# A change to a kernel

A Trainium2 kernel in raw Bass. Each change is traced through the code before it is run; then its result is given, and at the end why.

## The inputs

From the reference program:

~~~python
kernel_name = 'mk_macaron_d2_jaxref_r8_97e4b3'
~~~

The reference program's inputs, by name, type and shape:

~~~text
L0_attn_x: float32 [32, 256, 128]
L0_attn_time_decay: float32 [128]
L0_attn_time_mix_k: float32 [1, 1, 128]
L0_attn_time_mix_v: float32 [1, 1, 128]
L0_attn_time_mix_r: float32 [1, 1, 128]
L0_attn_Wk: float32 [128, 128]
L0_attn_Wv: float32 [128, 128]
L0_attn_Wr: float32 [128, 128]
L0_attn_Wo: float32 [128, 128]
L0_attn_ln_g: float32 [128]
L0_attn_ln_b: float32 [128]
L0_ffn_gate_w: float32 [128, 8]
L0_ffn_w1: float32 [8, 128, 512]
L0_ffn_w2: float32 [8, 512, 128]
L1_attn_Wq: float32 [128, 128]
L1_attn_Wk: float32 [128, 128]
L1_attn_Wv: float32 [128, 128]
L1_attn_Wo: float32 [128, 128]
L1_attn_Wig: float32 [128, 4]
L1_attn_big: float32 [4]
L1_attn_Wfg: float32 [128, 4]
L1_attn_bfg: float32 [4]
L1_attn_norm_w: float32 [4, 32]
L1_attn_Wdown: float32 [128, 128]
L1_ffn_w_gate: float32 [128, 8]
L1_ffn_w_g: float32 [8, 128, 176]
L1_ffn_w_u: float32 [8, 128, 176]
L1_ffn_w_d: float32 [8, 176, 128]
~~~

## The kernel

This version passes the check below. Parts that the changes do not touch are left out, as marked.

~~~python
import itertools
import math
from contextlib import ExitStack
import concourse.bass as bass
from concourse import mybir
F32 = mybir.dt.float32
F32R = mybir.dt.float32r
U32 = mybir.dt.uint32
I32 = mybir.dt.int32
BF16 = mybir.dt.bfloat16
ACT = mybir.ActivationFunctionType
ALU = mybir.AluOpType
AX = mybir.AxisListType
P = 128
B, T, C = 32, 256, 128
TP = T // P
# ... lines 17 to 32 left out
FB = 4
XC = B // FB
META, GATES, RS, ROW = C, C + 4, C + 6, C + 8
LAYERS = ("choice", "rwkv", "choice", "top2", "mlstm", "top2")
# ... lines 37 to 40 left out
def apart(eng, sem, value, passed):
    if not (isinstance(value, int) and value <= 0):
        eng.wait_ge(sem, value).then_inc(passed, 1)
def inside(b, n=B):
    return not isinstance(b, int) or 0 <= b < n
# ... lines 46 to 53 left out
class Layer:
    def stand(self, layer, run):
        self.layer, self.run, self.o = layer, run, run * B
        self.x0 = layer * B - self.o
        self.norm.layer, self.norm.o = layer, self.o
        self.ahead = layer > 0 and LAYERS[layer - 1] == "rwkv"
    def moments_next(self, dve, b, u):
        if self.has(b):
            self.sh.moments.moments_of(dve, self.layer + 1, b - self.o, u)
    def scale_next(self, pool, b, u):
        if self.has(b):
            self.sh.moments.scale(pool, self.layer + 1, b - self.o, u)
    def has(self, b):
        return not isinstance(b, int) or inside(b - self.o)
class Chain:
    def __init__(self, sem, per, base=0):
        self.sem, self.per, self.base = sem, per, base
    def begin(self, b):
        self.b, self.k = b, 0
    def link(self, eng, ins, passed=None):
        self.k += 1
        ins.then_inc(self.sem, 1)
        if passed is not None:
            apart(eng, self.sem, self.base + self.b * self.per + self.k, passed)
        else:
            eng.wait_ge(self.sem, self.base + self.b * self.per + self.k)
    def end(self):
        assert self.k == self.per, (self.k, self.per)
class Memory:
    def __init__(self, nc, base):
        self.nc, self.at, self.top = nc, base, 0
# ... lines 85 to 93 left out
class Shared:
    def __init__(self, nc, ctx, args, out):
# ... lines 96 to 98 left out
        self.rows = m.take("X", [P, NT, ROW])
        self.X = self.rows[:, :, 0:C]
        self.ident = m.take("ident", [P, P])
        self.mhalf = m.take("minus_half", [P, 16])
        self.mone = m.take("minus_one", [P, FB * TP])
# ... lines 104 to 111 left out
        self.x_loaded = [self.sem(f"x_loaded{c}") for c in range(XC)]
        self.consts = self.sem("consts_ready")
        self.passed = self.sem("passed")
        self.x_done = self.sem("x_done")
        self.gates_in = self.sem("gate_weights_in")
        self.weights_loaded, self.weights_hi, self.weights_lo = (self.sem(f"weights_{n}") for n in ("loaded", "hi_done", "lo_done"))
        self.layer_in, self.layer_setup = self.sem("layer_weights_in"), self.sem("layer_setup_steps")
        self.moments = Moments(self)
# ... lines 120 to 124 left out
    def constants(self, pool):
# ... lines 126 to 130 left out
        pool.iota(self.iota_i[:, :], [[1, T]], base=0, channel_multiplier=0).then_inc(self.consts, 1)
        pool.iota(self.iota_pi[:, :], [[P, TP]], base=0, channel_multiplier=1).then_inc(self.consts, 1)
        pool.wait_ge(self.consts, 6)
        pool.affine_select(out=self.ident[:, :], in_=self.ident[:, :], compare_op=ALU.not_equal, fill=1.0,
                           base=0, pattern=[[-1, P]], channel_multiplier=1).then_inc(self.consts, 1)
        pool.tensor_copy(self.iota_tok[:, :], self.iota_i[:, :]).then_inc(self.consts, 1)
        pool.tensor_copy(self.iota_part[:, :], self.iota_pi[:, :]).then_inc(self.consts, 1)
class Moments:
    def __init__(self, sh):
        mem, self.sh = sh.mem, sh
        self.st = mem.take("bnstats", [P, 2, FB * TP, 6])
        self.mv = mem.take("moments", [P, 2, FB * TP, 2])
        self.small = mem.take("rstd_steps", [P, 2, 4, FB * TP])
        self.nm = mem.take("negmean", [P, B, TP])
        self.rs = mem.take("rstd", [P, B, TP])
        self.stats, self.moments, self.scaled = sh.sem("stats_done"), sh.sem("moments_done"), sh.sem("scaled")
# ... lines 147 to 156 stand in the diff
        n = layer * B + b
        apart(dve, self.sh.x_done, n - B + 1, self.sh.passed)
        self.take(dve, n, 1, b, slice(0, TP), u)
    def stats_of(self, dve, layer, b, u):
        if inside(b):
            n = layer * B + b
            apart(dve, self.sh.x_done, n - B + 1, self.sh.passed)
            self.spread(dve, n, 1, b, slice(0, TP), u)
    def gather_of(self, dve, layer, b, u):
        if inside(b):
            self.gather(dve, layer * B + b, 1, slice(0, TP), u)
    def scale(self, pool, layer, b, u):
        if layer < len(LAYERS) and inside(b):
            self.rstd(pool, layer, b, 1, b, slice(0, TP), u)
    def moments_loaded(self, dve, layer, c, between):
        n = layer * B + FB * c
        if c == 0:
            dve.wait_ge(self.scaled, n)
        dve.wait_ge(self.sh.x_loaded[c], 32).then_inc(self.sh.x_done, FB)
        apart(dve, self.scaled, n - FB, self.sh.passed)
        for k in range(FB):
            between(FB * (c - 1) + k - 2)
            for t in range(TP * k, TP * k + TP):
                i = dve.bn_stats(self.st[:, c % 2, t, :], self.sh.X[:, TP * FB * c + t, :])
        i.then_inc(self.stats, FB)
        self.gather(dve, n, FB, slice(0, FB * TP), c % 2)
    def scale_loaded(self, pool, layer, c):
        self.rstd(pool, layer, c, FB, FB * c, slice(0, FB * TP), c % 2)
    def moments_first(self, dve):
        for c in range(XC):
            dve.wait_ge(self.sh.x_loaded[c], 16)
            self.take(dve, FB * c, FB, FB * c, slice(0, FB * TP), c % 2)
    def scale_first(self, pool):
        for c in range(XC):
            self.rstd(pool, 0, c, FB, FB * c, slice(0, FB * TP), c % 2)
# ... lines 192 to 194 left out
    def spread(self, dve, n, count, b, tiles, u):
        apart(dve, self.scaled, n - count, self.sh.passed)
        for t in range(tiles.stop):
            i = dve.bn_stats(self.st[:, u, t, :], self.sh.X[:, bass.ds(TP * b + t, 1), :])
        i.then_inc(self.stats, count)
    def gather(self, dve, n, count, tiles, u):
        apart(dve, self.stats, n + count, self.sh.passed)
        for t in range(tiles.stop):
            i = dve.bn_aggr(self.mv[:, u, t, :], self.st[:, u, t, :])
        i.then_inc(self.moments, count)
    def rstd(self, pool, layer, k, count, b, tiles, u):
        n, ch = layer * B + b, self.chains[layer]
        sm = self.small[:, u, :, tiles]
        flat = lambda t: t[:, bass.ds(b, count), :].rearrange("p a t -> p (a t)")
        half, one = self.sh.mhalf[:, tiles], self.sh.mone[:, tiles]
        ch.begin(k)
        apart(pool, self.moments, n + count, self.sh.passed)
# ... lines 212 to 224 stand in the diff
        i.then_inc(self.scaled, count)
class Normed:
    def __init__(self, sh, tag, mem):
        self.sh, self.layer, self.o = sh, 0, 0
        self.xn = mem.take(f"{tag}_xn", [P, 2, TP, C])
        self.centred, self.done = sh.sem(f"{tag}_xn_centred"), sh.sem(f"{tag}_xn_done")
    def both(self, b):
        m, at = self.sh.moments, bass.ds(b - self.o, 1)
        return (t[:, at, :].rearrange("p a t -> p (a t)") for t in (m.nm, m.rs))
    def gpsimd(self, pool, b, u, xn_free, other=0):
        apart(pool, self.sh.moments.scaled, self.layer * B + b - self.o + 1, self.sh.passed)
        xn_free()
        self.spread(pool, b, u, self.centred, self.done, other)
    def spread(self, pool, b, u, centred, done, other=0):
        nm, rs = (t.unsqueeze(2).to_broadcast([P, TP, C]) for t in self.both(b))
        xn = self.xn[:, u, :, :]
# ... lines 241 to 253 stand in the diff
    CONSTS = 9
    def __init__(self, sh, mem, runs):
        self.sh = sh
        nc = sh.nc
        self.upper = mem.take("rt_upper", [P, P], BF16)
        self.ones = mem.take("rt_ones", [P, P], BF16)
        self.desc = mem.take("rt_desc", [P, E])
        self.ones28 = mem.take("rt_ones28", [P, Top2.PAIRS])
        self.blank_row = mem.take("rt_blank", [P, ROW])
# ... lines 263 to 265 left out
        self.y.append(sh.out.rearrange("p n c -> (p n) c"))
    def constants(self, pool):
# ... lines 268 to 273 left out
        pool.iota(self.sh.rows[:, :, META + 3].bitcast(I32), [[1, NT]], base=0, channel_multiplier=NT).then_inc(made, 1)
# ... lines 275 to 277 left out
        pool.affine_select(out=self.upper[:, :], in_=self.upper[:, :], compare_op=ALU.is_gt, fill=0.0, base=0,
# ... lines 279 to 285 left out
class Top2(Layer):
# ... lines 287 to 289 left out
    RB = B // ROUNDS
# ... lines 291 to 295 left out
    RING = 16
    NAMES = 8
    YR = 8
    def __init__(self, sh, tag, w, dispatch, mem):
        self.sh, self.w, self.dispatch = sh, w, dispatch
# ... lines 301 to 323 left out
        self.pu, self.ph, self.py, self.px = (sh.psum[:, 0:2, :], sh.psum[:, 2:4, :]), bk[4], bk[5:7], bk[7]
        self.pw = bk[6:8]
        s = lambda n: sh.sem(f"{tag}_{n}")
        self.xT_ready, self.xT_done, self.scored = s("xT_ready"), s("xT_done"), s("scored")
# ... lines 328 to 345 left out
        part, link = place
        order = self.ORDERS[self.run]
        before = order[:order.index((r, part))]
# ... lines 349 to 352 left out
        self.layer, self.run, self.o = layer, run, run * B
# ... lines 354 to 370 left out
    def turn(self, pe, k):
        pe.wait_ge(self.sh.x_done, (self.layer - 1) * B + k + 1)
        need(pe, self.xT_done, self.o + k - 1)
        for t in range(TP):
            i = pe.transpose(self.pt[k % 2][:, t * P:(t + 1) * P], self.sh.X[:, TP * k + t, :], self.sh.ident[:, :])
        i.then_inc(self.xT_ready, 1)
# ... lines 377 to 412 left out
    def tensor(self, pe):
        sh, w, ident = self.sh, self.w, self.sh.ident
        def centre_up(e):
            pe.wait_ge(w.split.loaded, 16 * (w.split.loads + len(w.parts)))
# ... lines 417 to 436 left out
        def up(i, u):
# ... lines 438 to 441 left out
            for n, at in enumerate(pairs):
                out = self.pu[u % 2][:, n, 0:self.UP]
                w_hi, w_lo = w.w[:, bass.ds(at, self.UP)], w.w[:, self.UP:][:, bass.ds(at, self.UP)]
# ... lines 445 to 454 left out
        def down(i, u):
# ... lines 456 to 460 left out
            for n, (tile, at) in enumerate(((w.w[:, first:], a), (w.mixed, p), (w.w[:, first + 2 * C:], b))):
                k = slice(n * P, (n + 1) * P)
                pe.matmul(out[:, 0:2 * C], self.hhi[:, u % 4, k], tile[:, bass.ds(at, 2 * C)], start=(n == 0), stop=False)
                m = pe.matmul(out[:, 0:C], self.hlo[:, u % 4, k], tile[:, bass.ds(at, C)], start=False, stop=(n == 2))
# ... lines 465 to 482 left out
    def copies(self, act, first, last):
        w, o = self.w, self.o
        for k in range(first, last):
            act.wait_ge(self.xT_ready, o + k + 1)
# ... lines 487 to 494 left out
    def scalar(self, act):
        w = self.w
        self.copies(act, self.AHEAD[self.run], B)
        for r in range(self.CHOSEN_AHEAD[self.run], self.ROUNDS):
            self.gate_exp(act, r)
        if not self.run:
            for e in range(E):
                act.wait_ge(w.centred, e + 2)
                act.activation(w.up_hi[:, e, :], self.pw[e % 2][:, 0:self.UP], ACT.Copy).then_inc(self.sh.weights_hi, 1)
            w.split.scalar(act)
        def xhi(i, u):
            act.wait_ge(self.x_ready, self.count(i, u))
            need(act, self.up_done, self.count(i, u, -2))
            act.activation(self.xhi[:, u % 2, :], self.px[:, 0:P], ACT.Copy).then_inc(self.xhi_done, 1)
        def silu(i, u):
            act.wait_ge(self.up_done, self.count(i, u))
            need(act, self.h_done, self.count(i, u, -2))
            rs = self.xs[:, u % self.RING, RS:RS + 1]
            act.activation(self.silu[:, u % 2, :, :], self.pu[u % 2][:, :, 0:M1], ACT.Silu, scale=rs).then_inc(self.silu_done, 1)
        def hhi(i, u):
            act.wait_ge(self.h_ready, self.count(i, u))
            need(act, self.down_done, self.count(i, u, -4))
            act.activation(self.hhi[:, u % 4, :], self.ph[:, 0:3 * P], ACT.Copy).then_inc(self.hhi_done, 1)
        def yev(i, u):
            act.wait_ge(self.down_done, self.count(i, u))
            need(act, self.y_done, self.count(i, u, -2))
            act.activation(self.yl[:, u % 2, :], self.py[u % 2][:, 0:C], ACT.Copy).then_inc(self.yev_done, 1)
        def step(i, u):
            if self.block(i, u):
                silu(i, u)
            if self.block(i, u, 2):
                xhi(i, u + 2)
            if self.block(i, u, -3):
                yev(i, u - 3)
            if self.block(i, u, -1):
                hhi(i, u - 1)
        xhi(0, 0)
        xhi(0, 1)
        self.blocks(act, step, 0, self.NBLK + 2)
    def link(self, dve, ins, place=None):
        self.k += 1
        ins.then_inc(self.route, 1)
        dve.wait_ge(self.route, self.k)
        assert place is None or self.k == self.mark(*place), (self.k, place)
# ... lines 539 to 546 left out
    def choose(self, dve, r):
        sh, d, RT, E8, G = self.sh, self.dispatch, self.RT, E, self.PAIRS
        link = lambda ins, place=None: self.link(dve, ins, place)
# ... lines 550 to 564 left out
        link(dve.scalar_tensor_tensor(out=key8, in0=gap8, scalar=0.0, in1=desc, op0=ALU.is_ge, op1=ALU.mult))
# ... lines 566 to 568 left out
        link(dve.scalar_tensor_tensor(out=gap8, in0=eq8, scalar=-BIG, in1=gap8, op0=ALU.mult, op1=ALU.add))
# ... lines 570 to 572 left out
        dve.wait_ge(sh.moments.scaled, self.layer * B + self.RB * (r + 1))
        rs = sh.moments.rs[:, r * self.RB:(r + 1) * self.RB, :].rearrange("p b t -> p (b t)")
# ... lines 575 to 584 left out
        link(dve.scalar_tensor_tensor(out=tk(9), in0=tk(7), scalar=-13.0, in1=tk(7), op0=ALU.add, op1=ALU.mult))
        link(dve.scalar_tensor_tensor(out=tk(10), in0=tk(9), scalar=-0.5, in1=tk(8), op0=ALU.mult, op1=ALU.add))
# ... lines 587 to 615 left out
        link = lambda ins, place=None: self.link(dve, ins, place)
# ... lines 617 to 637 left out
        link(dve.scalar_tensor_tensor(out=pg(4), in0=pg(3), scalar=0.0, in1=pg(7), op0=ALU.is_gt, op1=ALU.mult))
# ... lines 639 to 647 left out
    def vector(self, dve):
        sh, w = self.sh, self.w
        for r, part in self.ORDERS[self.run][self.PARTS_AHEAD[self.run]:]:
            (self.choose_whole if part == "choose" else self.page)(dve, r)
        if not self.run:
            for e in range(E):
                dve.wait_ge(sh.weights_hi, w.split.splits - E + e + 1)
                dve.tensor_tensor(w.up_lo[:, e, :], self.pw[e % 2][:, 0:self.UP], w.up_hi[:, e, :].bitcast(F32),
                                  ALU.subtract).then_inc(sh.weights_lo, 1)
            w.split.rest(dve)
        assert self.k == self.begun(1) - 1, (self.k, self.begun(1))
        def xlo(i, u):
            dve.wait_ge(self.xhi_done, self.count(i, u))
            dve.tensor_tensor(self.xlo[:, u % 2, :], self.px[:, 0:P], self.xhi[:, u % 2, :].bitcast(F32),
                              ALU.subtract).then_inc(self.xlo_done, 1)
        def hidden(i, u):
            dve.wait_ge(self.silu_done, self.count(i, u))
            need(dve, self.h_ready, self.count(i, u, -2))
            for n in range(2):
                g = self.xs[:, u % self.RING, GATES + n:GATES + n + 1]
                j = dve.scalar_tensor_tensor(out=self.h[:, u % 2, n * M1:(n + 1) * M1], in0=self.silu[:, u % 2, n, :], scalar=g,
                                             in1=self.pu[u % 2][:, n, M1:2 * M1], op0=ALU.mult, op1=ALU.mult)
            j.then_inc(self.h_done, 1)
        def hlo(i, u):
            dve.wait_ge(self.hhi_done, self.count(i, u))
            dve.tensor_tensor(self.hlo[:, u % 4, :], self.ph[:, 0:3 * P], self.hhi[:, u % 4, :].bitcast(F32),
                              ALU.subtract).then_inc(self.hlo_done, 1)
        def total(i, u):
            v, n = self.ring(i, u, -self.YR, self.YR)
            dve.wait_ge(self.yev_done, self.count(i, u))
            if self.block(i, u, -self.YR) or self.run:
                apart(dve, self.y_sent[v], 16 * n, sh.passed)
            dve.tensor_tensor(self.y[:, v, :], self.yl[:, u % 2, :], self.py[u % 2][:, C:2 * C], ALU.add).then_inc(self.y_done, 1)
        def step(i, u):
            if self.block(i, u):
                hidden(i, u)
            if self.block(i, u, 2):
                xlo(i, u + 2)
            if self.block(i, u, -1):
                hlo(i, u - 1)
            if self.block(i, u, -3):
                total(i, u - 3)
        xlo(0, 0)
        xlo(0, 1)
        self.blocks(dve, step, 0, self.NBLK + 2)
# ... lines 693 to 704 left out
        sh, d = self.sh, self.dispatch
# ... lines 706 to 727 left out
    def sync(self, sp):
# ... lines 729 to 732 left out
        def load(i, u):
# ... lines 734 to 737 left out
            sp.dma_start(self.xs[:, m, :], d.region[self.run][bass.ds(P * (self.RING * i + u), P), :]).then_inc(self.xs_in[m], 16)
# ... lines 739 to 747 left out
        for c in range(XC):
            part = slice(c * NT // XC, (c + 1) * NT // XC)
            sp.dma_start(self.sh.X[:, part, :], rows[:, part, :]).then_inc(self.sh.x_loaded[c], 16)
            if c == 0:
                self.follow.load_weights(sp)
class Top2Weights:
    def __init__(self, sh, mem):
        self.sh = sh
# ... lines 756 to 770 left out
    def sync(self, sp):
# ... lines 772 to 774 left out
        sp.dma_start(self.up[:, :, :], self.sh.args["t2_up"]).then_inc(self.split.loaded, 16)
# ... lines 776 to 782 left out
class Choice(Layer):
# ... lines 784 to 786 left out
    BH = B // 2
    def __init__(self, sh, tag, w, mem):
        self.sh, self.w, self.after = sh, w, None
        self.norm = Normed(sh, tag, mem)
# ... lines 791 to 831 left out
        self.ph, self.py, self.pghi, self.pglo = bk[0:2], (bk[2], bk[7]), bk[3], bk[4]
# ... lines 833 to 836 left out
        self.xT_ready, self.xT_done, self.scored = s("xT_ready"), s("xT_done"), s("scored")
# ... lines 838 to 915 left out
    def turn_first(self, pe, b, u):
# ... lines 917 to 919 left out
        elif k % FB == 0:
            pe.wait_ge(self.sh.x_loaded[k // FB], 16)
# ... lines 922 to 925 left out
        i.then_inc(self.xT_ready, 1)
    def pscore(self, h):
        return self.sh.banks[7] if h and not self.ahead else self.psc
    def first_xT(self, act, b, u):
        act.wait_ge(self.xT_ready, b + 1)
# ... lines 931 to 939 left out
    def tensor(self, pe):
        sh, w, ident, GS = self.sh, self.w, self.sh.ident, self.GS
# ... lines 942 to 996 left out
        def scatter(b, ub):
# ... lines 998 to 1000 left out
            for t in range(TP):
                o = self.psc[:, t * 2 * C:(t + 1) * 2 * C]
                for n in range(EP):
                    both = self.yhl[:, ub, n, :, :].rearrange("p a c -> p (a c)")
# ... lines 1005 to 1052 left out
    def scalar(self, act):
# ... lines 1054 to 1105 left out
        def exponential(h):
            act.wait_ge(self.soft, self.SOFT * (2 * self.run + h) + 3)
            half = self.logit[:, h, :, :].rearrange("p n e -> p (n e)")
            act.activation(half, half, ACT.Exp).then_inc(self.soft, 1)
# ... lines 1110 to 1129 left out
    def vector(self, dve):
        sh, X = self.sh, self.sh.X
        def softmax(h):
            before = self.SOFT * (2 * self.run + h)
            def link(i, k):
                i.then_inc(self.soft, 1)
                dve.wait_ge(self.soft, before + k)
            by = lambda t: t[:, h, :].unsqueeze(2).to_broadcast([P, NT // 2, E])
            half = slice(h * TP * self.BH * E, (h + 1) * TP * self.BH * E)
            score = self.pscore(h)[:, half].rearrange("p (n e) -> p n e", e=E)
            rs = sh.moments.rs[:, h * self.BH:(h + 1) * self.BH, :].rearrange("p b t -> p (b t)")
            logit = self.logit[:, h, :, :]
            dve.wait_ge(self.scored, self.o + B if self.ahead else (h + 1) * self.BH)
            dve.wait_ge(sh.moments.scaled, self.layer * B + (h + 1) * self.BH)
# ... lines 1144 to 1192 left out
        def hlo(g, e):
            n = E * g + e
            for c in range(2):
                dve.wait_ge(self.hhi_done, 2 * n + c + 1)
                k = slice(2 * c, 2 * c + 2)
                flat = lambda t: t[:, e % 2, k, :].rearrange("p c s -> p (c s)")
# ... lines 1199 to 1268 left out
    def gpsimd(self, pool):
        sh = self.sh
        def again(q, uq):
            apart(pool, self.xlo_done, q - 1, sh.passed)
            self.norm.spread(pool, q, uq, self.norm.centred, self.norm.done)
            apart(pool, self.pick_used, TP * (q - 1), sh.passed)
            apart(pool, self.norm.done, q + 1, sh.passed)
            pool.tensor_scalar(self.xhi[:, uq, :, :], self.norm.xn[:, uq, :, :], 1.0, 0.0, ALU.mult, ALU.add).then_inc(self.xhi_done, 1)
        def yhi(b, ub):
            apart(pool, self.scattered, b - 1, sh.passed)
            apart(pool, self.yw_done, b + 1, sh.passed)
# ... lines 1280 to 1301 left out
        pool.wait_ge(sh.moments.scaled, self.layer * B + B)
# ... lines 1303 to 1309 left out
        for i in range(split.steps if self.run else cut, split.steps):
# ... lines 1311 to 1313 left out
    def sync(self, sp):
# ... lines 1315 to 1319 left out
        def row(q, uq):
            need(sp, self.pick_done, TP * (q - 1))
            sp.dma_start(self.token_row[:, uq, :], self.token_dram[bass.ds(q - self.o, 1), :].to_broadcast([P, SLOTS])).then_inc(self.row_in[uq], 16)
# ... lines 1323 to 1331 left out
        self.sh = sh
# ... lines 1333 to 1355 left out
class Rwkv(Layer):
    COLS = ("decay", "mix_k", "mix_v", "mix_r", "ln_g", "ln_b")
    def __init__(self, sh, tag, mem):
        self.sh = sh
        self.norm = Normed(sh, tag, mem)
# ... lines 1361 to 1366 left out
        self.before = f("w_before", [P, 3, C])
# ... lines 1368 to 1375 left out
        self.xT_ready, self.x1_done, self.kv_done, self.r_done = s("xT_ready"), s("x1_done"), s("kv_done"), s("r_done")
# ... lines 1377 to 1381 left out
    def steps(self, eng, step):
# ... lines 1383 to 1402 left out
    def tensor_parts(self, pe):
        sh, ident = self.sh, self.sh.ident
        def turn(b, u):
            pe.wait_ge(self.norm.done, b + 1)
# ... lines 1407 to 1409 left out
            for t in range(TP):
                i = pe.transpose(self.px[:, t * P:(t + 1) * P], self.norm.xn[:, u, t, :], ident[:, :])
            i.then_inc(self.xT_ready, 1)
# ... lines 1413 to 1452 left out
    def scalar(self, act):
        _, step = self.scalar_parts(act)
        self.steps(act, step)
    def scalar_parts(self, act):
        def x1(b, u):
            act.wait_ge(self.xT_ready, b + 1)
            need(act, self.r_done, b - 1)
            act.activation(self.x1[:, u, 1:T + 1], self.px[:, 0:T], ACT.Identity, scale=self.cols[:, 4:5],
                           bias=self.cols[:, 5:6]).then_inc(self.x1_done, 1)
        def exps(b, u):
# ... lines 1463 to 1467 left out
            act.activation(self.er[:, u, :], self.pr[u][:, 0:T], ACT.Exp, scale=-1.0).then_inc(self.er_done, 1)
# ... lines 1469 to 1488 left out
    def vector(self, dve):
        sh, X = self.sh, self.sh.X
        def mix(b, u):
            last = lambda part: part(dve, self.layer + 1, b - 1, 1 - u)
            td = self.td[:, 0:1].to_broadcast([P, T])
            dve.wait_ge(self.ek_done, b + 1)
            dve.tensor_tensor(self.ekv[:, u, :], self.pkv[u][:, T:2 * T], self.ek[:, u, :], ALU.mult).then_inc(self.ekv_done, 1)
            dve.tensor_tensor_scan(self.den[:, u, :], td, self.ek[:, u, :], 0.0, ALU.mult, ALU.add)
            dve.wait_ge(self.ekv_done, b + 1)
            dve.tensor_tensor_scan(self.num[:, u, :], td, self.ekv[:, u, :], 0.0, ALU.mult, ALU.add).then_inc(self.scans_done, 1)
            if inside(b - 1):
                update(b - 1, 1 - u)
            dve.wait_ge(self.scans_done, b + 1)
            dve.wait_ge(self.er1_done, b + 1)
            dve.scalar_tensor_tensor(out=self.under[:, u, :], in0=self.den[:, u, :], scalar=1e-8, in1=self.er1[:, u, :],
                                     op0=ALU.add, op1=ALU.mult).then_inc(self.under_done, 1)
            last(sh.moments.stats_of)
            dve.wait_ge(self.under_done, b + 1)
            dve.reciprocal(self.over[:, u, :], self.under[:, u, :]).then_inc(self.over_done, 1)
            last(sh.moments.gather_of)
            dve.wait_ge(self.over_done, b + 1)
            need(dve, self.out_done, b - 1)
            dve.tensor_tensor(self.z[:, u, :], self.num[:, u, :], self.over[:, u, :], ALU.mult).then_inc(self.z_done, 1)
        def update(b, u):
            dve.wait_ge(self.out_done, b + 1)
            x = X[:, bass.ds(TP * b, TP), :]
            dve.tensor_tensor(x, x, self.po[u][:, 0:TP * C].rearrange("p (t c) -> p t c", t=TP), ALU.add).then_inc(sh.x_done, 1)
        def step(s, u):
            if inside(s):
                mix(s, u)
            if isinstance(s, int) and s == B:
                update(s - 1, 1 - u)
                sh.moments.moments_of(dve, self.layer + 1, s - 1, 1 - u)
        step(0, 0)
        self.steps(dve, step)
    def early_gpsimd(self, pool, n, free):
        norm, step = self.gpsimd_parts(pool)
        if n == 0:
            apart(pool, *free, self.sh.passed)
            norm(0, 0)
        if n == 2:
            norm(1, 1)
        if n == 4:
            norm(2, 0)
    def gpsimd(self, pool):
        _, step = self.gpsimd_parts(pool)
        self.steps(pool, step)
    def gpsimd_parts(self, pool):
        def er1(b, u):
            apart(pool, self.under_done, b - 1, self.sh.passed)
            apart(pool, self.er_done, b + 1, self.sh.passed)
            pool.tensor_scalar(self.er1[:, u, :], self.er[:, u, :], 1.0, 1.0, ALU.mult, ALU.add).then_inc(self.er1_done, 1)
        def norm(b, u):
            self.norm.gpsimd(pool, b, u, lambda: apart(pool, self.xT_ready, b - 1, self.sh.passed))
        def step(s, u):
            if isinstance(s, int) and s == 1:
                er1(0, 0)
                er1(1, 1)
                norm(3, 1)
                self.sh.moments.scale(pool, self.layer, B - 1, 1)
                return
            if inside(s + 2):
                norm(s + 2, u)
            if inside(s):
                er1(s, u)
            self.scale_next(pool, s - 2, u)
        return norm, step
class Mlstm(Layer):
    TRI = T + P
    ROUTED = 12, 22
    SERIES = 8
    THR = 5
    def __init__(self, sh, tag, mem):
        self.sh, self.after = sh, None
        self.norm = Normed(sh, tag, mem)
# ... lines 1564 to 1569 stand in the diff
        self.rstd_inverse = f("rstd_inverse", [P, NT])
        self.wvo = f("wvo", [P, 2 * C])
        self.wgate = f("wgate", [P, 2 * NH + E])
        self.bias = f("gate_bias", [P, 2 * NH])
        self.nw = f("norm_w", [P, 1])
        self.ones = f("ones", [P, 1])
        self.aT = f("aT", [P, TP, B * NH])
        self.emT = f("emT", [P, TP, B * NH])
        at = mem.at
        g = lambda n, s, d=F32: mem.take(f"{tag}_g_{n}", s, d)
# ... lines 1580 to 1603 left out
        self.xT_ready, self.xT_done, self.scored = s("xT_ready"), s("xT_done"), s("scored")
# ... lines 1605 to 1611 left out
        self.head = Chain(s("head_steps"), 5)
        self.hsum, self.mean_done = s("head_sum_done"), s("head_mean_done")
        self.cen_done, self.sq_done, self.var_done = s("cen_done"), s("sq_done"), s("var_done")
        self.rstd = Chain(s("head_rstd_steps"), 2)
# ... lines 1616 to 1618 left out
    def steps(self, step):
# ... lines 1620 to 1623 left out
    def load_weights(self, sp):
# ... lines 1625 to 1627 left out
        sp.dma_start(self.bias[:, :], a["ml_bias"].to_broadcast([P, 2 * NH])).then_inc(self.w_in, 16)
    def sync(self, sp):
# ... lines 1630 to 1634 left out
        def row(b, u):
            need(sp, self.d_done, b - 1)
            dst = self.run_row[:, u, :, :].rearrange("p h t -> p (h t)")
            sp.dma_start(dst, self.run_dram[bass.ds(b, 1), :].to_broadcast([P, NH * T])).then_inc(self.row_in[u], 16)
        pipeline(sp, row, 0, B - 1, 2, B - 3)
    def tensor(self, pe):
        sh, ident = self.sh, self.sh.ident
        def turn_first(b, u):
            pe.wait_ge(self.norm.done, b + 1)
            need(pe, self.xT_done, b - 1)
            for t in range(TP):
                i = pe.transpose(self.ps[u][:, t * P:(t + 1) * P], self.norm.xn[:, u, t, :], ident[:, :])
            i.then_inc(self.xT_ready, 1)
# ... lines 1648 to 1746 left out
        self.steps(step)
    def scalar(self, act):
        def xT(b, u):
            act.wait_ge(self.xT_ready, b + 1)
            act.activation(self.xT[:, b, :], self.ps[u][:, 0:T], ACT.Copy).then_inc(self.xT_done, 1)
        def qk(b, u):
            act.wait_ge(self.qk_ready, b + 1)
            need(act, self.s_done, NH * (b - 1))
            act.activation(self.qs[:, u, :], self.pq[:, 0:T], ACT.Copy, scale=float(DH) ** -0.5)
            act.activation(self.ks[:, u, :], self.pq[:, T:2 * T], ACT.Copy).then_inc(self.qk_done, 1)
        def vo(b, u):
# ... lines 1758 to 1762 left out
            act.activation(self.th[:, b % self.THR, :, :], src[:, :, C:2 * C], ACT.Tanh, scale=0.5).then_inc(self.vo_done, 1)
        def decay(b, u):
            act.wait_ge(self.row_in[u], 8 * (b - u) + 16)
            need(act, self.ct_done, NH * (b - 1))
            for h in range(NH):
                n = NH * b + h
                act.activation(self.logd[:, u, h, 0:T], self.run_row[:, u, h, :], ACT.Exp, bias=self.aT[:, 0, n:n + 1])
                i = act.activation(self.logd[:, u, h, T:], self.run_row[:, u, h, P:T], ACT.Exp, bias=self.aT[:, 1, n:n + 1])
# ... lines 1771 to 1784 left out
        def step(s, u):
# ... lines 1786 to 1788 left out
            if inside(s + 2):
                decay(s + 2, u)
            for r, first in enumerate(self.ROUTED):
                if s == first + 5:
                    self.after.gate_exp(act, r)
            if inside(s - 3):
                hT(s - 3, 1 - u)
            if inside(s - 1):
                square(s - 1, 1 - u)
            if inside(s):
# ... lines 1799 to 1806 stand in the diff
        act.activation(self.g_e[:, :, :], self.g_abs[:, :, :], ACT.Exp, scale=-1.0).then_inc(self.table_done, 1)
        act.wait_ge(self.setup, 3 + Rwkv.SETUP)
        act.activation(self.wdT[:, :], self.pav[:, 0:C], ACT.Copy).then_inc(self.setup, 1)
        act.wait_ge(self.setup, 5 + Rwkv.SETUP)
        act.activation(self.wd[:, C:], self.pav[:, C:C + E], ACT.Copy).then_inc(self.setup, 1)
        act.wait_ge(self.rows, 5)
        act.activation(self.r_em[:, :], self.r_m[:, :], ACT.Exp, scale=-1.0).then_inc(self.table_done, 1)
        act.wait_ge(self.cols_done, 1)
        qk(0, 0)
        vo(0, 0)
        decay(0, 0)
        decay(1, 1)
        self.steps(step)
    FIRST = 2 * NH + E
    GATE_STEPS = 1 + 3 + 4 + SERIES + 1 + 1
    def vector(self, dve):
        sh, X = self.sh, self.sh.X
        def gate_math():
            k = [0]
            def link(ins):
                k[0] += 1
                ins.then_inc(self.gates, 1)
                dve.wait_ge(self.gates, k[0])
            dve.wait_ge(self.scored, B)
            wide = self.bias[:, :].unsqueeze(1).to_broadcast([P, NT, 2 * NH])
# ... lines 1832 to 1842 left out
            flat = lambda t: t[:, :, :].rearrange("p t n -> p (t n)")
            fg, e, s, s2, acc, acc2 = (flat(t) for t in (self.g_fg, self.g_e, self.g_s, self.g_s2, self.g_acc, self.g_acc2))
            link(dve.scalar_tensor_tensor(out=flat(self.g_abs), in0=fg, scalar=-1.0, in1=fg, op0=ALU.mult, op1=ALU.max))
            dve.wait_ge(self.table_done, 2)
            dve.tensor_scalar(flat(self.g_neg), fg, 0.0, None, ALU.min)
# ... lines 1848 to 1858 left out
            link(dve.scalar_tensor_tensor(out=flat(self.g_lf), in0=b, scalar=-2.0, in1=flat(self.g_neg), op0=ALU.mult, op1=ALU.add))
            assert k[0] == self.GATE_STEPS, k
        def row_math():
            k = [0]
            def link(ins):
                k[0] += 1
                ins.then_inc(self.rows, 1)
                dve.wait_ge(self.rows, k[0])
# ... lines 1867 to 1874 left out
            flat = lambda t: t[:, :, :].rearrange("p t n -> p (t n)")
            dve.tensor_copy(flat(self.aT), self.pav[:, 0:T])
            dve.tensor_copy(flat(self.emT), self.pav[:, T:2 * T])
# ... lines 1878 to 1886 left out
        def heads(b, u):
            ch, n8 = self.head, self.n8
            ch.begin(b)
# ... lines 1890 to 1893 left out
            ch.link(dve, dve.scalar_tensor_tensor(out=n8[:, u, 0, :], in0=total, scalar=-1.0, in1=total, op0=ALU.mult, op1=ALU.max))
            em = self.emT[:, :, bass.ds(NH * b, NH)]
            two = lambda t: t.rearrange("p (t h) -> p t h", t=TP)
            ch.link(dve, dve.tensor_tensor(two(n8[:, u, 1, :]), two(n8[:, u, 0, :]), em, ALU.max))
            ch.link(dve, dve.tensor_scalar(n8[:, u, 0, :], n8[:, u, 1, :], EPS_HEAD, None, ALU.add))
            ch.link(dve, dve.reciprocal(n8[:, u, 1, :], n8[:, u, 0, :]))
            need(dve, self.cen_done, b - 1)
            ch.link(dve, dve.tensor_tensor(by(self.hv), self.av[:, u, :, 0:DH], wide(n8[:, u, 1, :]), ALU.mult))
            ch.end()
            dve.tensor_reduce(n8[:, u, 2, :], by(self.hv), AX.X, ALU.add).then_inc(self.hsum, 1)
        def variance(b, u):
            dve.wait_ge(self.sq_done, b + 1)
            dve.tensor_reduce(self.n8[:, u, 3, :], self.sq[:, u, :, :].rearrange("p t (h d) -> p (t h) d", d=DH),
                              AX.X, ALU.add).then_inc(self.var_done, 1)
        def gate_out(b, u):
            dve.wait_ge(self.hn_done, b + 1)
            need(dve, self.hT_ready, b - 1)
            flat = lambda t: t[:, u, :, :].rearrange("p t c -> p (t c)")
            dve.scalar_tensor_tensor(out=flat(self.hg), in0=self.th[:, b % self.THR, :, :].rearrange("p t c -> p (t c)"), scalar=1.0, in1=flat(self.hn), op0=ALU.add,
                                     op1=ALU.mult).then_inc(self.hg_done, 1)
        def update(b):
            dve.wait_ge(self.out_done, b + 1)
            x, score = X[:, TP * b:TP * b + TP, :], self.score[:, TP * b:TP * b + TP, :]
# ... lines 1917 to 1919 left out
        def step(s, u):
# ... lines 1921 to 1934 left out
            for r, first in enumerate(self.ROUTED):
                if s == first:
                    self.choosing = self.after.choose(dve, r)
                if first <= s < first + self.after.CHUNKED:
                    next(self.choosing, None)
            if s == B:
                self.after.page(dve, 0)
            if s == B + 1:
                self.after.page(dve, 1)
# ... lines 1944 to 1962 stand in the diff
        self.steps(step)
    def gpsimd(self, pool):
        sh = self.sh
        def causal(b, u):
            apart(pool, self.d_done, b + 1, sh.passed)
            for at in (0, T):
                d = self.logd[:, u, :, at:at + P]
                i = pool.affine_select(out=d, in_=d, compare_op=ALU.is_ge, fill=0.0, base=0, pattern=[[0, NH], [1, P]],
                                       channel_multiplier=-1)
# ... lines 1972 to 1974 left out
        def centre(b, u):
            n8 = self.n8
            apart(pool, self.hsum, b + 1, sh.passed)
            apart(pool, self.hn_done, b - 1, sh.passed)
# ... lines 1979 to 1981 left out
        def scale(b, u):
            n8, ch = self.n8, self.rstd
            ch.begin(b)
            apart(pool, self.var_done, b + 1, sh.passed)
            ch.link(pool, pool.tensor_scalar(n8[:, u, 4, :], n8[:, u, 3, :], 1.0 / DH, EPS_HEAD, ALU.mult, ALU.add))
            ch.link(pool, pool.tensor_tensor(n8[:, u, 5, :], n8[:, u, 4, :], sh.mhalf[:, 0:TP * NH], ALU.pow))
            ch.end()
            need(pool, self.hg_done, b - 1)
            pool.tensor_tensor(by(self.hn, u), by(self.d, u), wide(n8[:, u, 5, :]), ALU.mult).then_inc(self.hn_done, 1)
        def step(s, u):
# ... lines 1992 to 1995 left out
            if inside(s - 2):
                scale(s - 2, u)
# ... lines 1998 to 2007 left out
        self.steps(step)
class Split:
    def __init__(self, sh, tag, parts, stage_mem, after, loads=0, splits=0, pieces=1):
        self.sh, self.parts, self.after, self.loads, self.splits = sh, parts, after, loads, splits
        self.loaded, self.hi, self.lo = sh.weights_loaded, sh.weights_hi, sh.weights_lo
        self.told = set()
        self.pieces, self.steps = pieces, pieces * len(parts)
# ... lines 2015 to 2019 left out
    def sync(self, sp):
        need(sp, self.sh.x_done, self.after)
        for (_, _, name), st in zip(self.parts, self.stage):
            sp.dma_start(st, self.sh.args[name]).then_inc(self.loaded, 16)
# ... lines 2024 to 2030 left out
    def scalar_piece(self, act, i):
        if i == 0:
            act.wait_ge(self.loaded, 16 * (self.loads + len(self.parts)))
# ... lines 2034 to 2039 left out
    def scalar(self, act):
        for i in range(self.steps):
            self.scalar_piece(act, i)
    def rest(self, eng):
        for i in range(self.steps):
# ... lines 2045 to 2051 left out
    def ready(self, eng):
        eng.wait_ge(self.lo, self.splits + self.steps)
def build(nc, args, out):
    with ExitStack() as ctx:
        sh = Shared(nc, ctx, args, out)
        mem = sh.mem
        dispatch = Dispatch(sh, mem, LAYERS.count("top2"))
        base = mem.at
        layers = []
        first = {}
        choice_w = ChoiceWeights(sh, mem) if "choice" in LAYERS else None
        above = mem.at
        for n, kind in enumerate(LAYERS):
            if kind in first:
                layers.append((first[kind], n, 1))
                continue
            if kind == "choice":
# ... lines 2069 to 2072 left out
            elif kind == "top2":
                mem.at = base
# ... lines 2075 to 2079 left out
                w.free = (first["choice"].w1_done, 2 * E * Choice.NGRP * LAYERS.count("choice"))
                assert layer.big <= first["choice"].dead_end
                w.split = Split(sh, "t2", w.parts, mem, n * B, len(choice_w.parts) + 1, choice_w.split.steps + E)
            elif kind == "rwkv":
                mem.at = first["choice"].first_end if "choice" in first else above
                layer = Rwkv(sh, "rwkv", mem)
            elif kind == "mlstm":
                mem.at = above_top2 if "top2" in LAYERS else base
                layer = Mlstm(sh, "mlstm", mem)
                first["top2"].scores_by_run[1] = layer.score
                assert first["top2"].big <= layer.dead_end
            first[kind] = layer
            layers.append((layer, n, 0))
        def stand(n):
            layer, place, run = layers[n]
            if LAYERS[n] == "rwkv" and n + 1 < len(layers) and LAYERS[n + 1] == "choice":
# ... lines 2096 to 2098 left out
            if LAYERS[n] == "top2":
                layer.follow = layers[n + 1][0] if n + 1 < len(layers) else None
            if LAYERS[n] == "choice":
                layer.then = layers[n + 1][0] if LAYERS[n + 1] == "rwkv" else None
                if layer.then is not None:
                    layer.then.stand(*layers[n + 1][1:])
            if LAYERS[n] in ("choice", "mlstm"):
                layer.after = layers[n + 1][0] if LAYERS[n + 1] == "top2" else None
# ... lines 2107 to 2111 left out
        def _(sp):
            part = [slice(c * NT // XC, (c + 1) * NT // XC) for c in range(XC)]
            for c in range(XC):
                sp.dma_start(sh.X[:, part[c], :], args["x"][:, part[c], :]).then_inc(sh.x_loaded[c], 16)
# ... lines 2116 to 2132 left out
        def _(dve):
            if LAYERS[0] != "choice":
                sh.moments.moments_first(dve)
# ... lines 2136 to 2138 left out
        def _(pool):
            sh.constants(pool)
            choice_w.centring(pool)
            sh.moments.scale_first(pool)
# ... lines 2143 to 2172 left out
def kernel(**inputs):
# ... lines 2174 to 2178 left out
    args = {n: nc.dram_tensor(f"in_{n}", a.shape, F32, kind="ExternalInput").ap() for n, a in arrays.items()}
    out = nc.dram_tensor("out_x", (P, NT, C), F32, kind="ExternalOutput").ap()
# ... lines 2181 to 2184 left out
~~~

## The check

Each version is built for the chip and then run in the instruction-level simulator with its race detector on. The run must end, and the outputs must be finite and agree with the reference within bounds. A version can fail by a data race, a semaphore race, a deadlock, NaN or inf, wrong values, a read of memory that it has not written, or a refusal by the build. The simulator fills memory that was never written with NaN and refuses most reads of bytes that still belong to an earlier tile.

## Change 1, to the kernel above

~~~diff
--- before.py
+++ after.py
@@ -147,10 +147,12 @@
         steps = sh.sem("rstd_steps")
         self.chains, base = [], 0
         for n, kind in enumerate(LAYERS):
-            self.chains.append(Chain(steps, self.PER[kind == "rwkv"], base))
+            per = self.PER.get(kind, 1)
+            self.chains.append(Chain(steps, per, base))
             loaded = n == 0 or LAYERS[n - 1] == "top2"
-            base += (XC if loaded else B) * self.PER[kind == "rwkv"]
-    PER = (1, 6)
+            base += (XC if loaded else B) * per
+        self.shift = None
+    PER = {"rwkv": 6, "mlstm": 2}
     def moments_of(self, dve, layer, b, u):
         if layer == len(LAYERS) or not inside(b):
             return
@@ -212,13 +214,16 @@
         mean, var = self.mv[:, u, tiles, 0], self.mv[:, u, tiles, 1]
         pool.tensor_tensor(flat(self.nm), mean, one, ALU.mult)
         ch.link(pool, pool.tensor_scalar(sm[:, 0, :], var, 1.0, EPS_LN, ALU.mult, ALU.add))
-        if ch.per > 1:
+        if LAYERS[layer] == "rwkv":
             ch.link(pool, pool.tensor_tensor(sm[:, 1, :], sm[:, 0, :], half, ALU.pow))
             ch.link(pool, pool.tensor_tensor(sm[:, 2, :], sm[:, 1, :], sm[:, 1, :], ALU.mult))
             ch.link(pool, pool.tensor_tensor(sm[:, 2, :], sm[:, 2, :], var, ALU.mult), self.sh.passed)
             ch.link(pool, pool.tensor_scalar(sm[:, 2, :], sm[:, 2, :], 1.0, EPS_LN, ALU.mult, ALU.add))
             ch.link(pool, pool.tensor_tensor(sm[:, 3, :], sm[:, 2, :], half, ALU.pow))
             i = pool.tensor_tensor(flat(self.rs), sm[:, 1, :], sm[:, 3, :], ALU.mult)
+        elif LAYERS[layer] == "mlstm":
+            ch.link(pool, pool.tensor_tensor(flat(self.rs), sm[:, 0, :], half, ALU.pow))
+            i = pool.tensor_tensor(flat(self.shift), flat(self.nm), flat(self.rs), ALU.mult)
         else:
             i = pool.tensor_tensor(flat(self.rs), sm[:, 0, :], half, ALU.pow)
         ch.end()
@@ -241,13 +246,12 @@
         pool.tensor_tensor(xn, self.sh.X[:, bass.ds(TP * (b - self.o), TP), :], nm, ALU.add).then_inc(centred, 1)
         apart(pool, centred, b - other + 1, self.sh.passed)
         pool.tensor_tensor(xn, xn, rs, ALU.mult).then_inc(done, 1)
-    def vector(self, dve, b, u, xn_free):
-        apart(dve, self.sh.moments.scaled, self.layer * B + b - self.o + 1, self.sh.passed)
-        xn_free()
-        nm, rs = self.both(b)
+    def scalar(self, act, b, u):
+        act.wait_ge(self.sh.moments.scaled, self.layer * B + b + 1)
+        m = self.sh.moments
         for t in range(TP):
-            i = dve.tensor_scalar(self.xn[:, u, t, :], self.sh.X[:, bass.ds(TP * (b - self.o) + t, 1), :].rearrange("p a c -> p (a c)"),
-                                  nm[:, t:t + 1], rs[:, t:t + 1], ALU.add, ALU.mult)
+            i = act.activation(self.xn[:, u, t, :], self.sh.X[:, TP * b + t, :], ACT.Identity,
+                               scale=m.rs[:, b, t:t + 1], bias=m.shift[:, b, t:t + 1])
         i.then_inc(self.done, 1)
 class Dispatch:
     NONE = 2.0
@@ -1564,6 +1568,7 @@
         f = lambda n, s, d=F32: mem.take(f"{tag}_{n}", s, d)
         self.xT = f("xT", [P, B, T])
         self.dead_end = mem.at
+        sh.moments.shift = f("norm_shift", [P, B, TP])
         self.wq, self.wk, self.wd0, self.wd = f("wq", [P, C]), f("wk", [P, C]), f("wdown_in", [P, C]), f("wdown", [P, C + E])
         self.wdT = f("wdown_turned", [P, C])
         self.score = f("gate_scores", [P, NT, E])
@@ -1799,8 +1804,12 @@
                 avc(s, u)
             if s == B + 1:
                 self.after.gate_exp(act, 2)
+        self.norm.scalar(act, 0, 0)
+        self.norm.scalar(act, 1, 1)
         for b in range(B):
             xT(b, b % 2)
+            if inside(b + 2):
+                self.norm.scalar(act, b + 2, b % 2)
         act.wait_ge(self.gates, 1)
         act.activation(self.cap[:, :, :], self.raw[:, :, :], ACT.Tanh, scale=1.0 / CAPG).then_inc(self.table_done, 1)
         act.wait_ge(self.gates, 4)
@@ -1944,19 +1953,16 @@
                 self.after.choose_whole(dve, 2)
             if s == B + 3:
                 self.after.page(dve, 2)
-        def normalize(b):
+        def gate_weights(b):
             if b == 0:
                 dve.wait_ge(self.w_in, self.WEIGHTS_IN)
                 dve.tensor_copy(self.wgate[:, 2 * NH:], self.after.w.gate[:, :]).then_inc(self.setup, 1)
-            if inside(b):
-                self.norm.vector(dve, b, b % 2, lambda: apart(dve, self.xT_ready, b - 1, sh.passed))
         dve.wait_ge(sh.consts, sh.N_CONSTS)
         for c in range(XC):
-            sh.moments.moments_loaded(dve, self.layer, c, normalize)
-        for b in range(B - FB - 2, B):
-            normalize(b)
+            sh.moments.moments_loaded(dve, self.layer, c, gate_weights)
         dve.memset(self.ones[:, :], 1.0)
         dve.tensor_scalar(self.wd[:, 0:C], self.wd0[:, :], self.nw[:, 0:1], 0.5, ALU.mult, ALU.mult).then_inc(self.setup, 1)
+        dve.wait_ge(sh.moments.scaled, self.layer * B + B)
         dve.reciprocal(self.rstd_inverse[:, :], sh.moments.rs[:, :, :].rearrange("p b t -> p (b t)"))
         gate_math()
         row_math()
~~~

### Trace

1. The diff, hunk by hunk.
 - `Moments.__init__`: `PER` becomes a dictionary (rwkv 6, mlstm 2, others 1). It sets the chain lengths and bases on semaphore `rstd_steps`. `self.shift = None` is new.
 - `rstd`: a third branch for mlstm writes `rs` as a link, then `shift = nm * rs`, which carries the `scaled` increment.
 - `Normed`: `vector` goes and `scalar` comes. It writes `xn[:, u, t, :]` from X with `scale=rs`, `bias=shift`, and increments `xn_done`.
 - `Mlstm.__init__`: `norm_shift` [P, 32, 2] F32 is taken after `dead_end`.
 - `Mlstm.scalar`: `norm.scalar` runs for 0 and 1, then for b+2 after `xT(b)`.
 - `Mlstm.vector`: normalising leaves DVE, `gate_weights` keeps the b == 0 part, and a wait on `scaled` stands before the reciprocal.

2. Chain bases. With XC = 8 and B = 32, the layers are choice, rwkv, choice, top2, mlstm, top2. The steps are 8·1, 32·6, 32·1, 32·1, 8·2, 32·1, giving bases 0, 8, 200, 232, 264, 280. Layer 4 is loaded because `LAYERS[3] == "top2"`. `scale_loaded` calls `begin(c)`, so its links wait for 264 + 2c + 1 and 264 + 2c + 2. For c = 0 these are 265 and 266; for c = 7 they are 279 and 280. The next base is 280, so layer 5 starts at 281 for k = 0. `ch.end()` sees k = 2 and per = 2. For rwkv, links sm0, sm1, sm2, sm2, sm2, sm3 make 6. No wait value is off.

3. Is the new Pool branch ordered within itself? `nm` is written first, without an increment. Link 1 writes `sm[:, 0, :]` and is waited for; link 2 reads it, writes `rs` and is waited for. Then `shift` reads both. `rs` is covered by its own wait. `nm` was issued before both links. The Trainium skill's GPSIMD page warns that consecutive Pool instructions are no barrier between the cores and that a wait on a completion semaphore is. That completion needs all eight cores, and each Q7 takes its instructions in strict FIFO order. So link 1's completion on all cores puts `nm` behind it. Each core also touches only its own partitions here. Closed by `ch.link(pool, pool.tensor_tensor(flat(self.rs), ...))`, whose wait precedes the shift.

4. Shapes and legality. `flat` slices [P, 4, 2] into [P, 8] for `nm`, `rs` and `shift` alike. All are SBUF F32, legal for a Pool multiply. `half` is `mhalf[:, 0:8]` of 16 columns. `self.shift` is None only until `sh.moments.shift = f("norm_shift", [P, B, TP])` runs in `Mlstm.__init__`, which `build` reaches while making layers; the engine programs are emitted later, since they use the finished `layers` list. Layer 4 is the only one taking the branch.

5. Does the bias/scale form give the same value? `nm = mean * mone`, that is -mean; `rs = (var + eps)^-0.5`. ACTIVATE computes func(scale·x + bias), so X·rs + (-mean)·rs = (X - mean)·rs. The order of rounding differs, by fp32 amounts. Pointer scale and bias on `ACT.Identity` already stand in `Rwkv.scalar_parts` (`scale=self.cols[:, 4:5]`, `bias=self.cols[:, 5:6]`), and the ScalarE pages allow [P, 1] operands for both. `m.rs[:, b, t:t + 1]` is [P, 1]; input `X[:, TP * b + t, :]` and output `xn[:, u, t, :]` are both [P, 128].

6. Can ACT read X, `rs` or `shift` before they are written? Layer 4 and b = 0 wait for `scaled` ≥ 129. The count stands at 128 until chunk 0 adds FB = 4 with the `shift` instruction, giving 132. Waits 129 to 132 therefore all mean chunk 0. b = 4 waits for 133, met at 136; b = 31 waits for 160, met by chunk 7. The increment sits on `shift`, last after `rs`. X comes through `x_loaded[c] ≥ 32` on DVE, then `stats`, `moments`, and Pool's wait on `moments` before `scaled`. The reads are ordered behind the DMA.

7. Is `xn` overwritten while PE transposes it? b = 0 and 1 use slots 0 and 1 for the first time in this layer. `xT(0)` waits for `xT_ready` ≥ 1, meaning transpose 0 has finished; then `norm.scalar(2, 0)` rewrites slot 0. Middle trip b = 15: `xT_ready` ≥ 16, then batch 17 into slot 1. Last producing trip b = 29: waits 30, writes batch 31 into slot 1. `inside(32)` and `inside(33)` are false. Each batch is made exactly once and `xn_done` ends at 32. Each wait in `xT` stands ahead of the write on the same queue, so no race remains.

8. PE side: `turn_first(b)` waits for `norm.done` ≥ b + 1. Only the last of two activations increments, and ScalarE is strict FIFO, so the first tile is done as well. `done` now has ACT as its only source in the mlstm: `Normed.vector` was the former one, and no printed Mlstm line calls `norm.gpsimd`. No second incrementer can meet these waits.

9. Could this lock up? ACT makes 0 and 1 and waits for PE's transpose 0. PE needs `done` ≥ 1 and, for b = 2, `xT_done` ≥ 1, from `xT(0)`, which ACT issued before norm 2. Norm 4 follows `xT(2)` and needs chunk 1 scaled. For that DVE waits for `x_loaded[1]` and `scaled` ≥ 128; for c = 2 it waits for 132, chunk 0. Pool waits only for `moments` and its own chain. Neither DVE nor Pool waits for ACT in these printed loops, so there is no cycle.

10. `gate_weights` trips. `between(FB * (c - 1) + k - 2)` gives -6 to -3 for c = 0, -2 to 1 for c = 1, and 22 to 25 for c = 7. Value 0 occurs once, at c = 1 and k = 2. The removed tail covered 26 to 31 only, with no b = 0 action. `wgate` is copied once after `w_in`, so `self.nw` and `wd0` remain guarded for the later `wd` write. The `setup` increments from DVE keep number and order; ACT's waits at 3 and 5 plus `Rwkv.SETUP` are unchanged.

11. The removed DVE waits were `scaled` ≥ 128 + b + 1 and `xT_ready` ≥ b - 1. The first protected the reciprocal's read of all `rs`. Its replacement `dve.wait_ge(sh.moments.scaled, self.layer * B + B)` demands 160, reached after chunk 7. The second protected `xn`, which DVE no longer writes. The memset of `ones` and the `wd` write may now run earlier. They touch dedicated mlstm tiles, and X's reload (`x_loaded` ≥ 32) precedes them. Does `gate_math` start early? It begins with `dve.wait_ge(self.scored, B)`.

12. Later writes over what ACT reads. DVE `update(b)` changes X only after `out_done`, behind `gate_math` and thus behind `scored`, PE's transposes and `xn_done`. Layer 5's statistics rewrite `nm` and `rs` after those updates. `shift` is written once per entry and never again.

13. Memory for `shift`: 32·2·4 = 256 bytes per partition. It lies after `dead_end`, so the assertion `first["top2"].big <= layer.dead_end` keeps the routed-ahead top2 buffers below it, and before `at = mem.at`, so the gate scratch starts above it. The total cannot be formed because sizes are left out; growth is small. Older tiles at that address are finished before the reload that Pool's `moments` wait sits behind.

14. Weighing: no step leaves a fault. The riskiest new access is ACT's write of `xn` slot b % 2 for batch b + 2 while PE may be reading it, closed by `act.wait_ge(self.xT_ready, b + 1)` inside `xT(b)`. Left over are the unseen space total with 256 more bytes, and the changed rounding feeding a discrete top-2 choice. The forecast is that the version passes.

Verdict before the run: it passes the check (chance of passing: 88 in 100).

### Result

The version passed the check. It also gave the right result on a Trainium2 chip.

## Why change 1 passed

A near version failed with a data race:

~~~text
RaceCondition: Single-core race (core 0)
READ(rstd_62) without proper synchronization with prior op WRITE(rstd_62) which is Pool instruction #1138, but this READ is only synchronized with Pool instructions through #1135.
Prior Instruction I-38145 :  PL TensorTensor wait:S[rstd_steps]>=277 out=[dt.float32@rstd_62_set+48:[[64, 128], [1, 8]]] in=[dt.float32@rstd_steps_60_set:[[64, 128], [1, 8]], dt.float32@minus_half_51_set:[[16, 128], [1, 8]]] op=AluOpType.pow  update:S[rstd_steps]++1
Current Instruction I-32727 : DVE Reciprocal out=[dt.float32@mlstm_rstd_inverse_166_set:[[64, 128], [1, 64]]] in=[dt.float32@rstd_62_set:[[64, 128], [1, 64]]] 
~~~

From that version to this one:

~~~diff
--- before.py
+++ after.py
@@ -1963,4 +1963,5 @@
         dve.memset(self.ones[:, :], 1.0)
         dve.tensor_scalar(self.wd[:, 0:C], self.wd0[:, :], self.nw[:, 0:1], 0.5, ALU.mult, ALU.mult).then_inc(self.setup, 1)
+        dve.wait_ge(sh.moments.scaled, self.layer * B + B)
         dve.reciprocal(self.rstd_inverse[:, :], sh.moments.rs[:, :, :].rearrange("p b t -> p (b t)"))
         gate_math()
~~~

`rs` is written by Pool and read whole by DVE in `dve.reciprocal(self.rstd_inverse[:, :], ...)`. Before the change, `Normed.vector` made DVE wait on `scaled` for every batch, up to 128 + 31 + 1 = 160. Those waits also covered the reciprocal. The change moves normalising to ACT and takes them away.

What DVE still waits for in `moments_loaded` is `apart(dve, self.scaled, n - FB, ...)`. At c = 7, n is 156, so the value is 152, which covers chunks 0 to 5 only. ACT's own wait for 160 does not order DVE. The added `dve.wait_ge(sh.moments.scaled, self.layer * B + B)` demands 160. Chunk 7's `shift` instruction supplies it, after the link on its `rs` write.

The near version lacks only that line. Its message names the pair: the `Reciprocal` reading all 64 columns of `rstd_62`, and a Pool `pow` writing 8 columns from +48. That is chunk 6 (6·8 = 48), and `rstd_steps` >= 277 is its first link, 264 + 2·6 + 1. The read was synchronized with Pool only through #1135, and the write is #1138. This matches the 152 count.

The rule that a cross-engine read must be synchronized with its producer comes from the message and the Trainium skill's overview.

The trace in hindsight. The forecast was right. Step 11 decided it: it listed the removed `scaled` waits, saw that the first protected the reciprocal, and closed it with the wait for 160. It did not count the 152 that would otherwise remain. Step 14 ranked the `xn` slot reuse as riskiest; the near version's run shows that the reciprocal's read was the place that broke. Step 13's account of older tiles and of the space total rested on left-out lines; the pass shows no fault from either in the check. The pass and the right chip result also settle step 14's doubt about rounding before the top-2 choice, for the inputs run.

To carry over. When work that carried waits moves from one engine to another, list what else on the old engine those waits covered, and compare the highest value still awaited there with the count that the last producer of each later read supplies.
